# A change to a kernel

A Trainium2 kernel in raw Bass. Each change is traced through the code before it is run; then its result is given, and at the end why.

## The inputs

From the reference program:

~~~python
kernel_name = 'mk_macaron_d1_jaxref_r8_3f3598'
~~~

The reference program's inputs, by name, type and shape:

~~~text
L0_attn_x: float32 [2, 1024, 128]
L0_attn_q_w1: float32 [128, 128]
L0_attn_q_b1: float32 [128]
L0_attn_q_w2: float32 [128, 128]
L0_attn_q_b2: float32 [128]
L0_attn_k_w1: float32 [128, 128]
L0_attn_k_b1: float32 [128]
L0_attn_k_w2: float32 [128, 128]
L0_attn_k_b2: float32 [128]
L0_attn_v_w: float32 [128, 128]
L0_attn_v_b: float32 [128]
L0_attn_g_w: float32 [128, 128]
L0_attn_g_b: float32 [128]
L0_attn_p_w: float32 [128, 128]
L0_attn_p_b: float32 [128]
L0_ffn_cn_w1: float32 [128, 128]
L0_ffn_cn_b1: float32 [128]
L0_ffn_cn_w2: float32 [128, 64]
L0_ffn_cn_b2: float32 [64]
L0_ffn_cn_w3: float32 [64, 32]
L0_ffn_cn_b3: float32 [32]
L0_ffn_cn_w4: float32 [32, 1]
L0_ffn_cn_b4: float32 [1]
L0_ffn_gc_w1: float32 [128, 64]
L0_ffn_gc_b1: float32 [64]
L0_ffn_gc_w2: float32 [64, 32]
L0_ffn_gc_b2: float32 [32]
L0_ffn_gc_w3: float32 [32, 1]
L0_ffn_gc_b3: float32 [1]
L0_ffn_adaptive_range: float32 [1]
~~~

## The kernel

This version passes the check below. Parts that the changes do not touch are left out, as marked.

~~~python
import concourse.bass as bass
import concourse.mybir as mybir
from concourse.alu_op_type import AluOpType as ALU
from contextlib import ExitStack
B, N, D, H = 2, 1024, 128, 16
HD = D // H
SLOTS = B * N // D
T = N // SLOTS
GROUPS, GS = 4, SLOTS // 4
GW = GS * D
CYCLES = 3
ITEMS = CYCLES * GROUPS
SCALE = HD ** -0.5
EPS = 1e-5
EXP_TOP = 2.0 ** 60
BASE_COUPLING = 0.1
EARLY = dict(ident=(0, 128), w1=(128, 256), w1t=(256, 384), vec=(384, 400), sel=(400, 402))
# ... lines 18 to 23 stand in the diff
    return max(end for _, end in table.values())
def build(nc, x, early, net, att, rows, out):
    f32, bf16 = mybir.dt.float32, mybir.dt.bfloat16
    ACT = mybir.ActivationFunctionType
    scratch = nc.dram_tensor("x_mid_scratch", (B * N, D), f32).ap()
    with ExitStack() as ctx:
        def sb(name, shape, dt=f32):
            return ctx.enter_context(nc.sbuf_tensor(name, shape, dt))
        def sem(name):
            return ctx.enter_context(nc.semaphore(name))
        early_sb = sb("early_sb", [128, width(EARLY)])
# ... lines 35 to 41 left out
        def A(name):
            return att_sb[:, ATT[name][0]:ATT[name][1]]
        def vec(name, parts=128):
            at = EARLY["vec"][0] + VEC[name]
            return early_sb[0:parts, at:at + 1]
        ident = E("ident")
        derived = sb("derived", [128, 4])
        half_b4, half_gb3, range_07, range_03 = (derived[:, i:i + 1] for i in range(4))
        minus_half = sb("minus_half", [128, GS])
        ones_bf = sb("ones_bf", [128, 128], bf16)
# ... lines 52 to 59 left out
        x_mid = sb("x_mid", [128, SLOTS, D])
        x_att = sb("x_att", [128, SLOTS, D])
        x_out = sb("x_out", [128, SLOTS, D])
        ln = sb("ln", [128, SLOTS, D])
        tln = sb("tln", [128, SLOTS, D])
        lnT = sb("lnT", [128, SLOTS * D])
        pq = sb("pq", [128, SLOTS, 2, D])
        pre = sb("pre", [128, SLOTS, D])
        rot = sb("rot", [128, SLOTS, D])
        token_sum = sb("token_sum", [128, 2, GROUPS, B])
        stats = sb("stats", [128, 3 * GROUPS, GS, 6])
        moments = sb("moments", [128, 3 * GROUPS, GS, 2])
        small = sb("small", [128, 3 * GROUPS, 4, GS])
        h1 = sb("h1", [128, 2, GW])
# ... lines 74 to 80 stand in the diff
        h1q = sb("h1q", [128, B, SLOTS, T])
        h1k = sb("h1k", [128, B, SLOTS, T])
        vT = sb("vT", [128, B, SLOTS, T])
        gate = sb("gate", [128, SLOTS, D])
        qk = sb("qk", [128, 8, GS, D])
        am = sb("am", [128, B, D])
        ai = sb("ai", [128, B, D])
        zr = sb("zr", [128, B, D])
        zi = sb("zi", [128, B, D])
        mix = sb("mix", [128, B, D])
        og = sb("og", [128, H, SLOTS, HD])
        ogT = sb("ogT", [128, H, D])
        bank = [ctx.enter_context(nc.psum_tensor(f"bank{i}", [128, 512], f32)) for i in range(8)]
# ... lines 94 to 105 stand in the diff
            sem(n) for n in ("trans_done", "trans_read", "pq_done", "pq_read"))
        coupling_ready, rot_ready, finish_coef_ready, twisted_ready = (
            sem(n) for n in ("coupling_ready", "rot_ready", "finish_coef_ready", "twisted_ready"))
        pre_ready, l2_done, gelu2_done, l3_done, gelu3_done, l4_done, tanh_done = (
            sem(n) for n in ("pre_ready", "l2_done", "gelu2_done", "l3_done", "gelu3_done", "l4_done", "tanh_done"))
        gf_pe, gf_act, x_mid_ready, x_out_ready = (sem(n) for n in ("gf_pe", "gf_act", "x_mid_ready", "x_out_ready"))
        proj1_done, proj1_read, qk_done, exp_done, clamp_done, log_done, soft_done = (
            sem(n) for n in ("proj1_done", "proj1_read", "qk_done", "exp_done", "clamp_done", "log_done",
                             "soft_done"))
        a_done, am_ready, zsum_done, mix_ready, mixed_done, og_ready, proj_done, x_att_ready = (
            sem(n) for n in ("a_done", "am_ready", "zsum_done", "mix_ready", "mixed_done", "og_ready",
                             "proj_done", "x_att_ready"))
        def use_ln(f, g):
            return 24 * f + (0, 1, 3, 5)[g]
        def use_pre(f, s):
            return 24 * f + ((2, 4, 6, 7)[s] if s < GROUPS else GROUPS + s)
        def use_ln_att(g):
            return 16 + g
        def use_og(hg):
            return 20 + hg
        LN_SRC = [x_in, x_mid, x_att]
        def group(t, g):
            return t[:, GS * g:GS * g + GS]
        block = ctx.enter_context(nc.Block())
        @block.sync
        def _(sp):
# ... lines 132 to 137 left out
            for g in range(GROUPS):
                sp.wait_ge(x_mid_ready, g + 1)
                sp.dma_start(s_v[:, GS * g:GS * g + GS, :], group(x_mid, g)).then_inc(x_mid_stored, 16)
# ... lines 141 to 145 left out
            for g in range(GROUPS):
                sp.wait_ge(x_out_ready, g + 1)
                for b in range(B):
                    dst = out[N * b + GS * T * g:N * b + GS * T * (g + 1), :].rearrange("(h t) f -> t h f", t=T)
                    sp.dma_start(dst, x_out[T * b:T * b + T, GS * g:GS * g + GS, :]).then_inc(out_stored, 16)
            sp.wait_ge(out_stored, 16 * GROUPS * B)
        @block.gpsimd
        def _(pool):
            steps = [0]
            def then(ins):
# ... lines 156 to 211 stand in the diff
            then(nc.gpsimd.tensor_tensor(row_rest[:, :], row_rest[:, :], row_mid[:, :], ALU.subtract))
            then(nc.gpsimd.tensor_scalar(row_pick[:, :], row_hi[:, :], ident[0:3, 0:1], 0.0, ALU.mult, ALU.add))
            then(nc.gpsimd.tensor_scalar(row_part[:, :], row_mid[:, :], ident[0:3, 1:2], 0.0, ALU.mult, ALU.add))
            then(nc.gpsimd.tensor_tensor(row_pick[:, :], row_pick[:, :], row_part[:, :], ALU.add))
            then(nc.gpsimd.tensor_scalar(row_part[:, :], row_rest[:, :], ident[0:3, 2:3], 0.0, ALU.mult, ALU.add))
            nc.gpsimd.tensor_tensor(bias_rows[0:3, :], row_pick[:, :], row_part[:, :],
                                    ALU.add).then_inc(bias_rows_ready, 1)
# ... lines 219 to 233 stand in the diff
        def _(act):
            act.dma_start(early_sb[:, :], early).then_inc(early_loaded, 16)
            act.dma_start(net_sb[:, :], net).then_inc(net_loaded, 16)
            nc.scalar.preload_act_table_set("gelu_and_others")
            def take_transposed(use, dst, func=ACT.Identity, bias=0.0):
                act.wait_ge(trans_done, use + 1)
                nc.scalar.activation(dst, trans_ps[use % 2][:, :], func, bias=bias).then_inc(trans_read, 1)
            def gelu1(f, s):
                n = ITEMS * f + s
                if n >= 2:
                    act.wait_ge(l2_done, n - 1)
                take_transposed(use_pre(f, s), h1[:, n % 2], ACT.Gelu, vec("b1"))
            def gelu2(f, s):
                n = ITEMS * f + s
                act.wait_ge(l2_done, n + 1)
                if n >= 2:
                    act.wait_ge(l3_done, n - 1)
                nc.scalar.activation(h2[:, n % 2], l2_ps[:, 0:GW // 2], ACT.Gelu,
                                     bias=vec("b2")).then_inc(gelu2_done, 1)
            def gelu3(f, s):
                n = ITEMS * f + s
                act.wait_ge(l3_done, n + 1)
                if n >= 2:
                    act.wait_ge(l4_done, n - 1)
                nc.scalar.activation(h3[:, n % 2], l3_ps[:, 0:GW // 4], ACT.Gelu,
                                     bias=vec("b3")).then_inc(gelu3_done, 1)
            def tanh(f, s):
                n = ITEMS * f + s
                act.wait_ge(l4_done, n + 1)
                nc.scalar.activation(tf[:, n], l4_ps[:, 0:GS], ACT.Tanh, bias=half_b4, scale=0.5
                                     ).then_inc(tanh_done, 1)
            def take_ln(f, g):
                act.wait_ge(trans_done, use_ln(f, g) + 1)
                for b in range(B):
                    src = trans_ps[use_ln(f, g) % 2][:, :].rearrange("p (s b t) -> p b s t", s=GS, b=B)[:, b]
# ... lines 269 to 280 stand in the diff
                nc.scalar.activation(dst[:, :, 0:4:3], src[:, :, 2:0:-1], ACT.Identity)
                nc.scalar.activation(dst[:, :, 1:3], src[:, :, 3::-3], ACT.Identity,
                                     scale=-1.0).then_inc(tln_ready, 1)
            def context_step(f, k):
                act.wait_ge(gf_pe, 3 * f + k + 1)
                if k == 0:
                    ins = nc.scalar.activation(gf[0:64, f, 2:4], gf_ps[0:64, 8:10], ACT.Gelu, bias=vec("gc1", 64),
                                               scale=1.0 / N)
                elif k == 1:
                    wide = gf_ps[0:32, 16:18].unsqueeze(2).to_broadcast([32, B, T])
                    ins = nc.scalar.activation(g2x[:, f, :].rearrange("p (b t) -> p b t", b=B), wide, ACT.Gelu,
                                               bias=vec("gc2", 32))
                else:
# ... lines 294 to 340 stand in the diff
                    nc.scalar.activation(e, e, ACT.Ln, bias=1.0).then_inc(log_done, 1)
            nc.scalar.preload_act_table_set("gelu_and_others")
            for hg in range(GROUPS):
                take_transposed(use_og(hg), group(ogT, hg).rearrange("p h e -> p (h e)"))
            ffn(1)
        @block.vector
        def _(dve):
            steps = [0]
            def then(ins):
                steps[0] += 1
                ins.then_inc(dve_step, 1)
                dve.wait_ge(dve_step, steps[0])
            def bn_stats(n):
                layer, g = divmod(n, GROUPS)
                if layer == 0:
                    dve.wait_ge(x_loaded[g], 16)
                else:
                    dve.wait_ge((x_mid_ready, x_att_ready)[layer - 1], g + 1)
                for j in range(GS):
                    last = nc.vector.bn_stats(stats[:, n, j], LN_SRC[layer][:, GS * g + j])
                last.then_inc(stats_ready, 1)
                dve.wait_ge(stats_ready, n + 1)
                for j in range(GS):
                    last = nc.vector.bn_aggr(moments[:, n, j], stats[:, n, j])
                last.then_inc(moments_ready, 1)
            def normalise(g):
                dve.wait_ge(rstd_ready, g + 1)
                for j in range(GS):
                    last = nc.vector.tensor_scalar(ln[:, GS * g + j], x_in[:, GS * g + j],
# ... lines 370 to 387 stand in the diff
                    at = GS * g + j
                    if cycle == 1:
# ... lines 390 to 437 stand in the diff
            def mix_second(b):
                dve.wait_ge(zsum_done, b + 1)
                nc.vector.tensor_scalar(zr[:, b], bank[6 + b][:, D:2 * D], float(D), None, ALU.add)
                dve.wait_ge(am_ready, b + 1)
                then(nc.vector.tensor_tensor(ai[:, b], am[:, b], ident, ALU.add))
                then(nc.vector.reciprocal(zi[:, b], zr[:, b]))
                nc.vector.tensor_tensor(mix[:, b], ai[:, b], zi[:, b], ALU.mult).then_inc(mix_ready, 1)
            dve.wait_ge(att_loaded, 16)
            for n in range(8 + 3):
# ... lines 447 to 453 stand in the diff
                    nc.vector.tensor_scalar(e, e, EXP_TOP, None, ALU.min).then_inc(clamp_done, 1)
                if n == 8:
                    mix_first(0)
                if n == 9:
# ... lines 458 to 460 left out
            for g in range(GROUPS):
                dve.wait_ge(mixed_done, g + 1)
                nc.vector.tensor_tensor(og[:, :, GS * g:GS * g + GS, :].rearrange("p h j n -> p j h n"),
                                        bank[2 + g][:, :].rearrange("p (j h n) -> p j h n", j=GS, h=H),
                                        group(gate, g).rearrange("p j (h n) -> p j h n", h=H),
                                        ALU.mult).then_inc(og_ready, 1)
            dve.wait_ge(x_att_loaded, 16 * B)
            for hg in range(GROUPS):
                dve.wait_ge(proj_done, hg + 1)
# ... lines 470 to 484 stand in the diff
                pe.wait_ge(ln_ready, GROUPS * layer + g + 1)
                transpose_group(use, [ln[:, GS * g + j] for j in range(GS)])
            def products_pq(f, g):
                pe.wait_ge(trans_read, use_ln(f, g) + 1)
                for half in range(2):
                    if f or g:
                        pe.wait_ge(pq_read, 2 * (GROUPS * f + g) + half - 1)
                    for j in range(2):
                        at = D * (GS * g + 2 * half + j)
                        last = nc.tensor.matmul(pq_ps[half][:, 2 * D * j:2 * D * (j + 1)], lnT[:, at:at + D],
                                                early_sb[:, EARLY["w1"][0]:EARLY["w1t"][1]],
                                                start=True, stop=True)
                    last.then_inc(pq_done, 1)
            def transpose_pre(f, s):
                cycle, g = divmod(s, GROUPS)
# ... lines 500 to 509 stand in the diff
                if n:
                    pe.wait_ge(gelu2_done, n)
                if n == ITEMS:
                    pe.wait_ge(x_att_ready, 3)
                for half in range(2):
                    last = nc.tensor.matmul(l2_ps[64 * half:64 * half + 64, 0:GW // 2], W("w2"),
                                            h1[:, n % 2, GW // 2 * half:GW // 2 * (half + 1)],
                                            start=True, stop=True)
                last.then_inc(l2_done, 1)
            def layer3(f, s):
                n = ITEMS * f + s
                pe.wait_ge(gelu2_done, n + 1)
                if n:
                    pe.wait_ge(gelu3_done, n)
                if n == ITEMS:
                    pe.wait_ge(x_att_ready, 4)
                for half in range(2):
                    last = nc.tensor.matmul(l3_ps[64 * half:64 * half + 64, 0:D], W("w3"),
                                            h2[:, n % 2, D * half:D * half + D], start=True, stop=True)
                last.then_inc(l3_done, 1)
            def layer4(f, s):
                n = ITEMS * f + s
                pe.wait_ge(gelu3_done, n + 1)
                if n:
                    pe.wait_ge(tanh_done, n)
                nc.tensor.matmul(l4_ps[:, 0:GS], h3[:, n % 2], W("w4"), start=True, stop=True).then_inc(l4_done, 1)
            def context_step(f, k):
                if k == 0:
                    pe.wait_ge(trans_read, use_ln(f, GROUPS - 1) + 1)
                    for g in range(GROUPS):
                        ins = nc.tensor.matmul(gf_ps[0:64, 8:10], W("gc1"), token_sum[:, f, g],
                                               start=(g == 0), stop=(g == GROUPS - 1))
                else:
                    pe.wait_ge(gf_act, 3 * f + k)
                    if k == 1:
                        ins = nc.tensor.matmul(gf_ps[0:32, 16:18], W("gc2", 64), gf[0:64, f, 2:4],
                                               start=True, stop=True)
                    else:
                        ins = nc.tensor.matmul(gf_ps[:, 24:25], g2x[:, f], W("gc3", 32), start=True, stop=True)
# ... lines 549 to 573 stand in the diff
                                 start=True, stop=False, skip_group_check=True)
                for j, tile in enumerate(tiles):
# ... lines 576 to 597 stand in the diff
                       A("g")).then_inc(proj1_done, 1)
            def softplus_inputs(i):
# ... lines 600 to 612 stand in the diff
                if i == 0:
                    pe.wait_ge(tanh_done, ITEMS)
                for j in range(GS):
                    last = nc.tensor.matmul(bank[6 + b][:, 0:D], qk[:, 2 * i + 1, j], qk[:, 2 * i, j],
                                            start=(u == 0 and j == 0), stop=(u == 1 and j == GS - 1))
                if u == 1:
                    last.then_inc(a_done, 1)
            def z_sum(b):
                pe.wait_ge(am_ready, b + 1)
                nc.tensor.matmul(bank[6 + b][:, D:2 * D], A("ones"), am[:, b], start=True,
# ... lines 623 to 638 stand in the diff
                        last = nc.tensor.matmul(bank[2 + g][T * b:T * b + T, D * j:D * j + D],
                                                vT[:, b, GS * g + j, :], mix[:, b], start=True, stop=True)
                last.then_inc(mixed_done, 1)
            pe.wait_ge(og_ready, GROUPS)
# ... lines 643 to 645 left out
            for hg in range(GROUPS):
                if hg + 1 < GROUPS:
                    transpose_og(hg + 1)
                pe.wait_ge(trans_read, use_og(hg) + 1)
                biased(bank[2 + hg], "p", [ogT[:, GS * hg + j] for j in range(GS)], A("p")).then_inc(proj_done, 1)
            pe.wait_ge(x_att_ready, 2)
# ... lines 652 to 661 left out
    def put(dst, table, name, value, row=0, col=0):
# ... lines 663 to 674 left out
    for name, (value, times) in columns.items():
# ... lines 676 to 688 left out
    rows = np.tile(np.concatenate([a["attn_g_b"], a["attn_q_b2"], a["attn_k_b2"], a["attn_p_b"]])[None], (3, 1))
# ... lines 690 to 698 left out
~~~

## The check

Each version is built for the chip and then run in the instruction-level simulator with its race detector on. The run must end, and the outputs must be finite and agree with the reference within bounds. A version can fail by a data race, a semaphore race, a deadlock, NaN or inf, wrong values, a read of memory that it has not written, or a refusal by the build. The simulator fills memory that was never written with NaN and refuses most reads of bytes that still belong to an earlier tile. The race detector takes semaphore waits and drains, with what follows from them, as order. Queue order serves between TensorE's matmuls and transposes, except in the row-tile case below; on another engine it does not order a compute instruction's write after an earlier compute instruction's read, whatever the distance. It also counts as data races, when nothing orders them, two engines on one PSUM bank and 32-partition quadrant, reads included; two matmuls from different row tiles of one tiling mode into one bank and quadrant; and two Pool instructions in which different Q7 cores both read or both write the same 16 partitions, the cores being counted from each operand's start partition. A wait on an engine's compute instruction covers its earlier compute instructions. Most reads of SBUF or PSUM bytes last written under another tensor's name are refused, padding included.

## Change 1, to the kernel above

~~~diff
--- before.py
+++ after.py
@@ -18,6 +18,7 @@
 NET = dict(w2=(0, 64), w3=(64, 128), w4=(128, 132), gc1=(132, 196), gc2=(196, 228), gc3=(228, 229))
 ATT = dict(q1=(0, 128), k1=(128, 256), v=(256, 384), g=(384, 512), q2=(512, 640), k2=(640, 768),
            p=(768, 896), mask=(896, 1024), ones=(1024, 1152))
+C1, C2, PROD, SUM, AB2, TURN2, BASE, DIR, PART, AB3 = 0, 1, 2, 3, 4, 6, 8, 10, 12, 14
 VEC = dict(b1=0, b2=1, b3=2, q1=3, k1=4, v=5, b4=6, gc1=7, gc2=8, gc3=9, range=10)
 ROWS = dict(g=0, q2=1, k2=2, p=3)
 def width(table):
@@ -74,7 +75,7 @@
         h2 = sb("h2", [128, 2, GW // 2])
         h3 = sb("h3", [128, 2, GW // 4])
         tf = sb("tf", [128, 2 * ITEMS, GS])
-        coef = sb("coef", [128, 2 * GROUPS, 16, GS])
+        coef = sb("coef", [128, 2, 16, GROUPS, GS])
         gf = sb("gf", [128, 2, 8])
         g2x = sb("g2x", [32, 2, 128])
         alpha = sb("alpha", [128, 2])
@@ -94,12 +95,14 @@
         trans_ps = bank[0:2]
         pq_ps = bank[2:4]
         l2_ps, l3_ps, l4_ps, gf_ps = bank[4:8]
+        soft_ps = bank[2:6] + bank[0:2]
         x_loaded = [sem(f"x_loaded{g}") for g in range(GROUPS)]
         early_loaded, net_loaded, att_loaded, rows_loaded = (
             sem(n) for n in ("early_loaded", "net_loaded", "att_loaded", "rows_loaded"))
         x_mid_stored, x_att_loaded, out_stored = (sem(n) for n in ("x_mid_stored", "x_att_loaded", "out_stored"))
-        consts_ready, signs_ready, bias_rows_ready, pool_step, dve_step = (
-            sem(n) for n in ("consts_ready", "signs_ready", "bias_rows_ready", "pool_step", "dve_step"))
+        ones_ready, consts_ready, signs_ready, bias_rows_ready, pool_step, dve_step = (
+            sem(n) for n in ("ones_ready", "consts_ready", "signs_ready", "bias_rows_ready", "pool_step", "dve_step"))
+        alpha_ready, terms_ready, straight_ready = (sem(n) for n in ("alpha_ready", "terms_ready", "straight_ready"))
         stats_ready, moments_ready, rstd_ready, ln_ready, tln_ready = (
             sem(n) for n in ("stats_ready", "moments_ready", "rstd_ready", "ln_ready", "tln_ready"))
         trans_done, trans_read, pq_done, pq_read = (
@@ -156,56 +159,53 @@
                 steps[0] += 1
                 ins.then_inc(pool_step, 1)
                 pool.wait_ge(pool_step, steps[0])
-            def rstd(n, apply):
+            def rstd(n):
                 mv, o = moments[:, n], small[:, n]
                 pool.wait_ge(moments_ready, n + 1)
                 nc.gpsimd.tensor_scalar(o[:, 0], mv[:, :, 0], -1.0, 0.0, ALU.mult, ALU.add)
                 then(nc.gpsimd.tensor_scalar(o[:, 1], mv[:, :, 1], 1.0, EPS, ALU.mult, ALU.add))
                 then(nc.gpsimd.tensor_tensor(o[:, 2], o[:, 1], minus_half[:, :], ALU.pow))
-                ins = nc.gpsimd.tensor_tensor(o[:, 3], o[:, 2], o[:, 0], ALU.mult)
-                ins.then_inc(rstd_ready, 1)
-                if apply:
-                    pool.wait_ge(rstd_ready, n + 1)
-                    layer, g = divmod(n, GROUPS)
-                    for j in range(GS):
-                        last = nc.gpsimd.tensor_scalar(ln[:, GS * g + j], LN_SRC[layer][:, GS * g + j],
-                                                       o[:, 2, j:j + 1], o[:, 3, j:j + 1], ALU.mult, ALU.add)
-                    last.then_inc(ln_ready, 1)
+                nc.gpsimd.tensor_tensor(o[:, 3], o[:, 2], o[:, 0], ALU.mult).then_inc(rstd_ready, 1)
             def rotate(f, g):
-                pool.wait_ge(coupling_ready, ITEMS * f + g + 1)
+                pool.wait_ge(coupling_ready, 2 * GROUPS * f + g + 1)
                 for j in range(GS):
                     at = GS * g + j
-                    last = nc.gpsimd.tensor_scalar(rot[:, at], pq[:, at, 0], coef[:, GROUPS * f + g, 0, j:j + 1],
+                    last = nc.gpsimd.tensor_scalar(rot[:, at], pq[:, at, 0], coef[:, f, C1, g, j:j + 1],
                                                    -1.0, ALU.mult, ALU.mult)
                 then(last)
                 nc.gpsimd.tensor_tensor(group(rot, g), group(rot, g), group(pq, g)[:, :, 1],
                                         ALU.add).then_inc(rot_ready, 1)
+            def finish_terms(f):
+                def rows(first, count=1):
+                    return coef[:, f, first:first + count].rearrange("p r g j -> p r (g j)")
+                pool.wait_ge(coupling_ready, 2 * GROUPS * (f + 1))
+                pool.wait_ge(alpha_ready, f + 1)
+                nc.gpsimd.tensor_tensor(rows(PROD), rows(C1), rows(C2), ALU.mult)
+                then(nc.gpsimd.tensor_tensor(rows(SUM), rows(C1), rows(C2), ALU.add))
+                for row, src, by, plus in ((AB2, PROD, -0.5, 0.5), (AB2 + 1, SUM, 0.5, 0.0),
+                                           (TURN2, SUM, -0.5, 0.0), (TURN2 + 1, PROD, -0.5, 0.5)):
+                    last = nc.gpsimd.tensor_scalar(rows(row), rows(src), by, plus, ALU.mult, ALU.add)
+                then(last)
+                nc.gpsimd.tensor_scalar(rows(DIR, 2), rows(TURN2, 2), range_03, 0.0, ALU.mult, ALU.add)
+                then(nc.gpsimd.tensor_scalar(rows(BASE, 2), rows(TURN2, 2), alpha[:, f:f + 1], 0.0,
+                                             ALU.mult, ALU.add))
+                nc.gpsimd.tensor_tensor(rows(BASE, 2), rows(BASE, 2), rows(AB2, 2),
+                                        ALU.add).then_inc(terms_ready, 1)
             def scale_twisted(f, g):
                 pool.wait_ge(tln_ready, GROUPS * f + g + 1)
                 pool.wait_ge(finish_coef_ready, GROUPS * f + g + 1)
                 for j in range(GS):
                     t = tln[:, GS * g + j]
-                    last = nc.gpsimd.tensor_scalar(t, t, coef[:, GROUPS * f + g, 12, j:j + 1], 0.0,
+                    last = nc.gpsimd.tensor_scalar(t, t, coef[:, f, AB3 + 1, g, j:j + 1], 0.0,
                                                    ALU.mult, ALU.add)
                 last.then_inc(twisted_ready, 1)
             nc.gpsimd.memset(minus_half[:, :], -0.5)
-            nc.gpsimd.memset(ones_bf[:, :], 1.0)
+            nc.gpsimd.memset(ones_bf[:, :], 1.0).then_inc(ones_ready, 1)
             then(nc.gpsimd.memset(bias_rows[:, :], 0.0))
-            rstd(0, apply=False)
+            for g in range(GROUPS):
+                rstd(g)
+            pool.wait_ge(rows_loaded, 16)
             pool.wait_ge(early_loaded, 16)
-            pool.wait_ge(rstd_ready, 1)
-            for p in (0, 96):
-                m = early_sb[p:p + 32, EARLY["w1t"][0]:EARLY["w1t"][1]]
-                ins = nc.gpsimd.tensor_scalar(m, m, -1.0, 0.0, ALU.mult, ALU.add)
-                ins.then_inc(signs_ready, 1)
-            pool.wait_ge(signs_ready, 2)
-            nc.gpsimd.tensor_scalar(half_b4, vec("b4"), 0.5, 0.0, ALU.mult, ALU.add)
-            nc.gpsimd.tensor_scalar(half_gb3, vec("gc3"), 0.5, 0.0, ALU.mult, ALU.add)
-            nc.gpsimd.tensor_scalar(range_07, vec("range"), 0.7, 0.0, ALU.mult, ALU.add)
-            nc.gpsimd.tensor_scalar(range_03, vec("range"), 0.3, 0.0, ALU.mult, ALU.add).then_inc(consts_ready, 1)
-            for g in range(1, GROUPS):
-                rstd(g, apply=False)
-            pool.wait_ge(rows_loaded, 16)
             then(nc.gpsimd.tensor_copy(row_hi[:, :], rows_sb[:, :]))
             then(nc.gpsimd.tensor_tensor(row_rest[:, :], rows_sb[:, :], row_hi[:, :], ALU.subtract))
             then(nc.gpsimd.tensor_copy(row_mid[:, :], row_rest[:, :]))
@@ -219,15 +219,17 @@
             pool.wait_ge(bias_rows_ready, 1)
             for g in range(GROUPS):
                 rotate(0, g)
-            for g in range(GROUPS):
-                scale_twisted(0, g)
-                if g >= 1:
-                    rstd(GROUPS + g - 1, apply=True)
-            rstd(2 * GROUPS - 1, apply=True)
-            for g in range(GROUPS):
-                rstd(2 * GROUPS + g, apply=True)
+            finish_terms(0)
+            scale_twisted(0, 0)
+            for g in range(GROUPS):
+                if g + 1 < GROUPS:
+                    scale_twisted(0, g + 1)
+                rstd(GROUPS + g)
+            for g in range(GROUPS):
+                rstd(2 * GROUPS + g)
             for g in range(GROUPS):
                 rotate(1, g)
+            finish_terms(1)
             for g in range(GROUPS):
                 scale_twisted(1, g)
         @block.scalar
@@ -269,12 +271,14 @@
                     dst = lnT[:, GW * g:GW * g + GW].rearrange("p (s b t) -> p b s t", s=GS, b=B)[:, b]
                     last = nc.scalar.activation(dst, src, ACT.Identity, accum_out=token_sum[:, f, g, b:b + 1])
                 last.then_inc(trans_read, 1)
-            def take_pq(f, g):
-                for half in range(2):
-                    act.wait_ge(pq_done, 2 * (GROUPS * f + g) + half + 1)
-                    at = GS * g + 2 * half
-                    nc.scalar.activation(pq[:, at:at + 2].rearrange("p s k e -> p (s k e)"), pq_ps[half][:, :],
-                                         ACT.Identity).then_inc(pq_read, 1)
+            def normalise(n):
+                act.wait_ge(rstd_ready, n + 1)
+                layer, g = divmod(n, GROUPS)
+                act.wait_ge((x_mid_ready, x_att_ready)[layer - 1], g + 1)
+                for j in range(GS):
+                    last = nc.scalar.activation(ln[:, GS * g + j], LN_SRC[layer][:, GS * g + j], ACT.Identity,
+                                                scale=small[:, n, 2, j:j + 1], bias=small[:, n, 3, j:j + 1])
+                last.then_inc(ln_ready, 1)
             def twist(f, g):
                 src = group(ln, g).rearrange("p s (q e) -> p s q e", q=4)
                 dst = group(tln, g).rearrange("p s (q e) -> p s q e", q=4)
@@ -294,47 +298,75 @@
                     ins = nc.scalar.activation(gf[:, f, 6:7], gf_ps[:, 24:25], ACT.Tanh, bias=half_gb3, scale=0.5)
                 ins.then_inc(gf_act, 1)
             def ffn(f):
-                take_ln(f, 0)
-                for k in range(ITEMS + 4):
-                    if k + 1 < GROUPS:
-                        take_ln(f, k + 1)
-                    if k == GROUPS - 1:
-                        context_step(f, 0)
-                    if k < GROUPS:
-                        take_pq(f, k)
-                    if k == GROUPS - 1:
+                for g in range(2):
+                    if f:
+                        normalise(2 * GROUPS + g)
+                for g in range(2):
+                    take_ln(f, g)
+                for k in range(GROUPS):
+                    if k >= 1:
+                        gelu2(f, k - 1)
+                    gelu1(f, k)
+                    if k >= 2:
+                        tanh(f, k - 2)
+                    if k >= 1:
+                        gelu3(f, k - 1)
+                    if k == 2:
                         context_step(f, 1)
-                    if k == GROUPS:
-                        context_step(f, 2)
-                    if 1 <= k < ITEMS + 1:
-                        gelu1(f, k - 1)
-                    if k >= 4:
-                        tanh(f, k - 4)
-                    if 3 <= k < ITEMS + 3:
-                        gelu3(f, k - 3)
-                    if 2 <= k < ITEMS + 2:
-                        gelu2(f, k - 2)
-                    if ITEMS - GROUPS <= k < ITEMS:
-                        twist(f, k - (ITEMS - GROUPS))
+                    if k + 2 < GROUPS:
+                        if f:
+                            normalise(2 * GROUPS + k + 2)
+                        take_ln(f, k + 2)
+                    if k in (1, 2):
+                        context_step(f, 2 * k - 2)
+                gelu1(f, GROUPS)
+                for k in range(GROUPS, ITEMS + 2):
+                    tanh(f, k - 2)
+                    if k < ITEMS + 1:
+                        gelu2(f, k - 1)
+                    if k + 1 < ITEMS:
+                        gelu1(f, k + 1)
+                    if k < ITEMS + 1:
+                        gelu3(f, k - 1)
+                    if GROUPS <= k < 2 * GROUPS:
+                        twist(f, k - GROUPS)
             act.wait_ge(early_loaded, 16)
+            for dst, src, by in ((half_b4, "b4", 0.5), (half_gb3, "gc3", 0.5), (range_07, "range", 0.7),
+                                 (range_03, "range", 0.3)):
+                ins = nc.scalar.activation(dst, vec(src), ACT.Identity, scale=by)
+            ins.then_inc(consts_ready, 1)
+            for p in (0, 96):
+                m = early_sb[p:p + 32, EARLY["w1t"][0]:EARLY["w1t"][1]]
+                ins = nc.scalar.activation(m, m, ACT.Identity, scale=-1.0)
+            ins.then_inc(signs_ready, 1)
             act.wait_ge(consts_ready, 1)
             ffn(0)
-            for g in range(GROUPS):
-                take_transposed(use_ln_att(g), lnT[:, GW * g:GW * g + GW])
-                for i, (dst, bias) in enumerate(((h1q, vec("q1")), (h1k, vec("k1")), (vT, vec("v")), (gate, 0.0))):
-                    act.wait_ge(proj1_done, 4 * g + i + 1)
-                    if i == 3:
-                        d, src = group(dst, g).rearrange("p s e -> p (s e)"), bank[2 + i][:, :]
-                    else:
-                        d = dst[:, :, GS * g:GS * g + GS, :].rearrange("p b s t -> p s b t")
-                        src = bank[2 + i][:, :].rearrange("p (s b t) -> p s b t", s=GS, b=B)
-                    nc.scalar.activation(d, src, ACT.Gelu, bias=bias).then_inc(proj1_read, 1)
+            def take_proj1(g, i):
+                dst, bias = ((h1q, vec("q1")), (h1k, vec("k1")), (vT, vec("v")), (gate, 0.0))[i]
+                act.wait_ge(proj1_done, 4 * g + i + 1)
+                if i == 3:
+                    d, src = group(dst, g).rearrange("p s e -> p (s e)"), bank[2 + i][:, :]
+                else:
+                    d = dst[:, :, GS * g:GS * g + GS, :].rearrange("p b s t -> p s b t")
+                    src = bank[2 + i][:, :].rearrange("p (s b t) -> p s b t", s=GS, b=B)
+                nc.scalar.activation(d, src, ACT.Gelu, bias=bias).then_inc(proj1_read, 1)
+            normalise(GROUPS)
+            take_transposed(use_ln_att(0), lnT[:, 0:GW])
+            for g in range(GROUPS):
+                take_proj1(g, 0)
+                if g + 1 < GROUPS:
+                    normalise(GROUPS + g + 1)
+                take_proj1(g, 1)
+                take_proj1(g, 2)
+                if g + 1 < GROUPS:
+                    take_transposed(use_ln_att(g + 1), lnT[:, GW * (g + 1):GW * (g + 2)])
+                take_proj1(g, 3)
             nc.scalar.preload_act_table_set("natural_log_exp_and_others")
             for n in range(8 + 2):
                 if n < 8:
                     act.wait_ge(qk_done, n + 1)
                     e = qk[:, n].rearrange("p s e -> p (s e)")
-                    nc.scalar.activation(e, bank[2 + n % 4][:, :], ACT.Exp).then_inc(exp_done, 1)
+                    nc.scalar.activation(e, soft_ps[n % 6][:, :], ACT.Exp).then_inc(exp_done, 1)
                 if n >= 2:
                     act.wait_ge(clamp_done, n - 1)
                     e = qk[:, n - 2].rearrange("p s e -> p (s e)")
@@ -370,18 +402,18 @@
                                                    small[:, g, 2, j:j + 1], small[:, g, 3, j:j + 1],
                                                    ALU.mult, ALU.add)
                 last.then_inc(ln_ready, 1)
-            def cf(f, g, a, b=None):
-                c = coef[:, GROUPS * f + g]
-                return c[:, a] if b is None else c[:, a:b]
-            def coupling(f, s):
-                n = ITEMS * f + s
-                dve.wait_ge(tanh_done, n + 1)
-                nc.vector.tensor_scalar(cf(f, s % GROUPS, s // GROUPS), tf[:, n], range_03, alpha[:, f:f + 1],
-                                        ALU.mult, ALU.add).then_inc(coupling_ready, 1)
-                dve.wait_ge(coupling_ready, n + 1)
+            def take_pq(f, g):
+                for half in range(2):
+                    dve.wait_ge(pq_done, 2 * (GROUPS * f + g) + half + 1)
+                    at = GS * g + 2 * half
+                    nc.vector.tensor_copy(pq[:, at:at + 2].rearrange("p s k e -> p (s k e)"),
+                                          pq_ps[half][:, :]).then_inc(pq_read, 1)
             def update(f, s):
                 cycle, g = divmod(s, GROUPS)
-                coupling(f, s - GROUPS)
+                dve.wait_ge(tanh_done, ITEMS * f + s - GROUPS + 1)
+                nc.vector.tensor_scalar(coef[:, f, C1 + cycle - 1, g], tf[:, ITEMS * f + s - GROUPS], range_03,
+                                        alpha[:, f:f + 1], ALU.mult, ALU.add).then_inc(coupling_ready, 1)
+                dve.wait_ge(coupling_ready, 2 * GROUPS * f + s - GROUPS + 1)
                 if cycle == 2:
                     dve.wait_ge(rot_ready, GROUPS * f + g + 1)
                 for j in range(GS):
@@ -390,48 +422,59 @@
                         turn, base = pq[:, at, 1], pq[:, at, 0]
                     else:
                         turn, base = rot[:, at], pre[:, at]
-                    last = nc.vector.scalar_tensor_tensor(
-                        pre[:, at], turn, cf(f, g, cycle - 1)[:, j:j + 1], base, ALU.mult, ALU.add)
-                last.then_inc(pre_ready, 1)
-                if cycle == 2:
-                    nc.vector.tensor_tensor(cf(f, g, 3), cf(f, g, 0), cf(f, g, 1), ALU.mult)
-                    then(nc.vector.tensor_tensor(cf(f, g, 4), cf(f, g, 0), cf(f, g, 1), ALU.add))
-                    for row, src, by, plus in ((5, 3, -0.5, 0.5), (8, 3, -0.5, 0.5), (6, 4, 0.5, 0.0),
-                                               (7, 4, -0.5, 0.0)):
-                        nc.vector.tensor_scalar(cf(f, g, row), cf(f, g, src), by, plus, ALU.mult, ALU.add)
-            def finish(f, g):
+                    nc.vector.scalar_tensor_tensor(
+                        pre[:, at], turn, coef[:, f, C1 + cycle - 1, g, j:j + 1], base,
+                        ALU.mult, ALU.add).then_inc(pre_ready, 1)
+            def finish_coef(f, g):
+                dve.wait_ge(tanh_done, ITEMS * f + 2 * GROUPS + g + 1)
+                dve.wait_ge(terms_ready, f + 1)
+                t = tf[:, ITEMS * f + 2 * GROUPS + g].unsqueeze(1).to_broadcast([128, 2, GS])
+                then(nc.vector.tensor_tensor(coef[:, f, PART:PART + 2, g], coef[:, f, DIR:DIR + 2, g], t,
+                                             ALU.mult))
+                nc.vector.tensor_tensor(coef[:, f, AB3:AB3 + 2, g], coef[:, f, PART:PART + 2, g],
+                                        coef[:, f, BASE:BASE + 2, g], ALU.add).then_inc(finish_coef_ready, 1)
+            def finish_straight(f, g):
                 src, dst = ((x_in, x_mid), (x_att, x_out))[f]
-                coupling(f, 2 * GROUPS + g)
-                c3 = cf(f, g, 2).unsqueeze(1).to_broadcast([128, 2, GS])
-                then(nc.vector.tensor_tensor(cf(f, g, 9, 11), cf(f, g, 7, 9), c3, ALU.mult))
-                nc.vector.tensor_tensor(cf(f, g, 11, 13), cf(f, g, 5, 7), cf(f, g, 9, 11),
-                                        ALU.add).then_inc(finish_coef_ready, 1)
                 dve.wait_ge(finish_coef_ready, GROUPS * f + g + 1)
                 for j in range(GS):
                     at = GS * g + j
                     last = nc.vector.scalar_tensor_tensor(
-                        dst[:, at], ln[:, at], cf(f, g, 11)[:, j:j + 1], src[:, at], ALU.mult, ALU.add)
-                then(last)
+                        dst[:, at], ln[:, at], coef[:, f, AB3, g, j:j + 1], src[:, at], ALU.mult, ALU.add)
+                last.then_inc(straight_ready, 1)
+            def finish_twisted(f, g):
+                dst = (x_mid, x_out)[f]
+                dve.wait_ge(straight_ready, GROUPS * f + g + 1)
                 dve.wait_ge(twisted_ready, GROUPS * f + g + 1)
                 nc.vector.tensor_tensor(group(dst, g), group(dst, g), group(tln, g),
                                         ALU.add).then_inc((x_mid_ready, x_out_ready)[f], 1)
             def ffn_cycles(f):
                 dve.wait_ge(consts_ready, 1)
                 dve.wait_ge(gf_act, 3 * f + 3)
-                then(nc.vector.tensor_scalar(alpha[:, f:f + 1], gf[:, f, 6:7], range_07, BASE_COUPLING,
-                                             ALU.mult, ALU.add))
+                nc.vector.tensor_scalar(alpha[:, f:f + 1], gf[:, f, 6:7], range_07, BASE_COUPLING,
+                                        ALU.mult, ALU.add).then_inc(alpha_ready, 1)
+                dve.wait_ge(alpha_ready, f + 1)
                 for s in range(GROUPS, ITEMS):
                     update(f, s)
+                finish_coef(f, 0)
+                finish_straight(f, 0)
+                for g in range(GROUPS):
+                    if g + 1 < GROUPS:
+                        finish_coef(f, g + 1)
+                        finish_straight(f, g + 1)
+                    finish_twisted(f, g)
+                    if f == 0:
+                        bn_stats(GROUPS + g)
             bn_stats(0)
             bn_stats(1)
             for g in range(GROUPS):
                 normalise(g)
                 if g + 2 < GROUPS:
                     bn_stats(g + 2)
+                if g == 2:
+                    take_pq(0, 0)
+            for g in range(1, GROUPS):
+                take_pq(0, g)
             ffn_cycles(0)
-            for g in range(GROUPS):
-                finish(0, g)
-                bn_stats(GROUPS + g)
             def mix_first(b):
                 dve.wait_ge(a_done, b + 1)
                 nc.vector.tensor_tensor(am[:, b], bank[6 + b][:, 0:D], A("mask"), ALU.mult).then_inc(am_ready, 1)
@@ -447,7 +490,7 @@
                 if n >= 3:
                     dve.wait_ge(log_done, n - 2)
                     e = qk[:, n - 3].rearrange("p s e -> p (s e)")
-                    nc.vector.tensor_tensor(e, e, bank[2 + (n - 3) % 4][:, :], ALU.max).then_inc(soft_done, 1)
+                    nc.vector.tensor_tensor(e, e, soft_ps[(n - 3) % 6][:, :], ALU.max).then_inc(soft_done, 1)
                 if n < 8:
                     dve.wait_ge(exp_done, n + 1)
                     e = qk[:, n].rearrange("p s e -> p (s e)")
@@ -470,15 +513,20 @@
                 r = group(x_att, hg).rearrange("p h e -> p (h e)")
                 nc.vector.tensor_tensor(r, bank[2 + hg][:, :], r, ALU.add).then_inc(x_att_ready, 1)
                 bn_stats(2 * GROUPS + hg)
+            for g in range(GROUPS):
+                take_pq(1, g)
             ffn_cycles(1)
-            for g in range(GROUPS):
-                finish(1, g)
         @block.tensor
         def _(pe):
-            def transpose_group(use, tiles):
+            def keep_warm(free_bank, times):
+                for _ in range(times):
+                    nc.tensor.matmul(free_bank[:, 0:128], ones_bf[:, :], ones_bf[:, :], start=True, stop=True)
+            def transpose_group(use, tiles, first_ready=None):
                 if use >= 2:
                     pe.wait_ge(trans_read, use - 1)
                 for j, tile in enumerate(tiles):
+                    if first_ready is not None:
+                        pe.wait_ge(pre_ready, first_ready + j)
                     last = nc.tensor.transpose(trans_ps[use % 2][:, D * j:D * j + D], tile, ident)
                 last.then_inc(trans_done, 1)
             def transpose_ln(layer, g, use):
@@ -500,10 +548,10 @@
                 if cycle == 0:
                     pe.wait_ge(pq_read, 2 * (GROUPS * f + g) + 2)
                     tiles = [pq[:, GS * g + j, 0] for j in range(GS)]
+                    transpose_group(use_pre(f, s), tiles)
                 else:
-                    pe.wait_ge(pre_ready, 2 * GROUPS * f + s - GROUPS + 1)
                     tiles = [pre[:, GS * g + j] for j in range(GS)]
-                transpose_group(use_pre(f, s), tiles)
+                    transpose_group(use_pre(f, s), tiles, first_ready=GS * (2 * GROUPS * f + s - GROUPS) + 1)
             def layer2(f, s):
                 n = ITEMS * f + s
                 pe.wait_ge(trans_read, use_pre(f, s) + 1)
@@ -549,25 +597,32 @@
                 ins.then_inc(gf_pe, 1)
             def ffn(f):
                 transpose_ln(2 * f, 0, use_ln(f, 0))
-                for k in range(ITEMS + 4):
+                transpose_ln(2 * f, 1, use_ln(f, 1))
+                products_pq(f, 0)
+                for k in range(GROUPS):
+                    transpose_pre(f, k)
+                    if k >= 2:
+                        layer4(f, k - 2)
+                    if k >= 1:
+                        layer3(f, k - 1)
+                    if k == 2:
+                        context_step(f, 1)
+                    if k + 2 < GROUPS:
+                        transpose_ln(2 * f, k + 2, use_ln(f, k + 2))
                     if k + 1 < GROUPS:
-                        transpose_ln(2 * f, k + 1, use_ln(f, k + 1))
-                    if k == GROUPS - 1:
-                        context_step(f, 0)
-                    if k < GROUPS:
-                        products_pq(f, k)
-                    if k == GROUPS - 1:
-                        context_step(f, 1)
-                    if k == GROUPS:
-                        context_step(f, 2)
-                    if 1 <= k < ITEMS + 1:
-                        transpose_pre(f, k - 1)
-                    if k >= 4:
-                        layer4(f, k - 4)
-                    if 3 <= k < ITEMS + 3:
-                        layer3(f, k - 3)
-                    if 2 <= k < ITEMS + 2:
-                        layer2(f, k - 2)
+                        products_pq(f, k + 1)
+                    if k in (1, 2):
+                        context_step(f, 2 * k - 2)
+                    layer2(f, k)
+                transpose_pre(f, GROUPS)
+                for k in range(GROUPS, ITEMS + 2):
+                    if k < ITEMS + 1:
+                        layer3(f, k - 1)
+                    layer4(f, k - 2)
+                    if k < ITEMS:
+                        layer2(f, k)
+                    if k + 1 < ITEMS:
+                        transpose_pre(f, k + 1)
             def biased(dst, row, tiles, weights):
                 bias = bias_rows[:, D * ROWS[row]:D * ROWS[row] + D].unsqueeze(1).to_broadcast([128, GS, D])
                 nc.tensor.matmul(dst[:, :].rearrange("p (j e) -> p j e", j=GS), ones_bf[:, :], bias,
@@ -576,22 +631,26 @@
                     last = nc.tensor.matmul(dst[:, D * j:D * j + D], tile, weights, start=False,
                                             stop=(j == GS - 1), skip_group_check=True)
                 return last
+            pe.wait_ge(ones_ready, 1)
+            keep_warm(gf_ps, 50)
             pe.wait_ge(early_loaded, 16)
             pe.wait_ge(net_loaded, 16)
-            pe.wait_ge(signs_ready, 2)
+            pe.wait_ge(signs_ready, 1)
             ffn(0)
             pe.wait_ge(gelu2_done, ITEMS)
             pe.wait_ge(gelu3_done, ITEMS)
             pe.wait_ge(att_loaded, 16)
             pe.wait_ge(bias_rows_ready, 1)
-            for g in range(GROUPS):
-                transpose_ln(1, g, use_ln_att(g))
+            transpose_ln(1, 0, use_ln_att(0))
+            for g in range(GROUPS):
                 pe.wait_ge(trans_read, use_ln_att(g) + 1)
                 for i, name in enumerate(("q1", "k1", "v")):
                     if g:
                         pe.wait_ge(proj1_read, 4 * (g - 1) + i + 1)
                     nc.tensor.matmul(bank[2 + i][:, :], A(name), lnT[:, GW * g:GW * g + GW],
                                      start=True, stop=True).then_inc(proj1_done, 1)
+                if g + 1 < GROUPS:
+                    transpose_ln(1, g + 1, use_ln_att(g + 1))
                 if g:
                     pe.wait_ge(proj1_read, 4 * g)
                 biased(bank[5], "g", [lnT[:, D * (GS * g + j):D * (GS * g + j + 1)] for j in range(GS)],
@@ -600,13 +659,15 @@
                 b, u = divmod(i, 2)
                 for x_, (h, row) in enumerate(((h1q, "q2"), (h1k, "k2"))):
                     n = 2 * i + x_
-                    if i < 2:
+                    if i == 2:
+                        pe.wait_ge(trans_read, use_ln_att(GROUPS - 1) + 1)
+                    elif i < 2:
                         pe.wait_ge(proj1_read, 4 * (GROUPS - 1) + n + 1)
                     else:
-                        pe.wait_ge(soft_done, n - 3)
+                        pe.wait_ge(soft_done, n - 5)
                     tiles = [h[:, b, 8 * u + 2 * j:8 * u + 2 * j + 2, :].rearrange("p s t -> p (s t)")
                              for j in range(GS)]
-                    biased(bank[2 + n % 4], row, tiles, A(row)).then_inc(qk_done, 1)
+                    biased(soft_ps[n % 6], row, tiles, A(row)).then_inc(qk_done, 1)
             def product_qk(i):
                 b, u = divmod(i, 2)
                 pe.wait_ge(soft_done, 2 * i + 2)
@@ -623,16 +684,16 @@
                                  stop=True).then_inc(zsum_done, 1)
             softplus_inputs(0)
             softplus_inputs(1)
+            softplus_inputs(2)
             product_qk(0)
-            softplus_inputs(2)
+            softplus_inputs(3)
             product_qk(1)
-            softplus_inputs(3)
             z_sum(0)
             product_qk(2)
             product_qk(3)
             z_sum(1)
             for g in range(GROUPS):
-                pe.wait_ge(soft_done, 4 + g + 1)
+                pe.wait_ge(soft_done, 8)
                 pe.wait_ge(mix_ready, B)
                 for j in range(GS):
                     for b in range(B):
~~~

### Trace

1. Hunks in order.
- Constants C1..AB3 name coef rows 0 to 15. `coef` goes from [128, 8, 16, 4] to [128, 2, 16, 4, 4], with the same bytes.
- `soft_ps` = banks 2,3,4,5,0,1. New semaphores: ones_ready, alpha_ready, terms_ready, straight_ready.
- Pool: `rstd` loses apply; `finish_terms` is new; signs and consts move to ScalarE.
- ScalarE: `normalise(n)` is new, `take_pq` leaves, `ffn` and the projection loop are reordered, Exp reads `soft_ps`.
- VectorE: `take_pq` arrives; `update` increments pre_ready per tile; finish is split in three.
- TensorE: `keep_warm`, per-tile pre_ready waits, reordered `ffn`, attention prefetch, six softplus banks.

2. Transposition order against use numbers. use_pre(0,0..3)=2,4,6,7; use_ln=0,1,3,5. TensorE in `ffn`: ln0 (0), ln1 (1), pre0 (2), ln2 (3; k=0), pre1 (4), ln3 (5; k=1), pre2 (6), pre3 (7), pre4 (8) and onward. ScalarE: take_ln 0,1, gelu1(0) (2), take_ln 2 (3), gelu1(1) (4), take_ln 3 (5), gelu1(2), gelu1(3), gelu1(4). Both sequences count up in step. f=1 starts at 24; attention uses 16..19 and og 20..23 lie between 15 and 24. They agree.

3. Deadlock at the head of `ffn(0)`? TensorE: pre0 waits pq_read>=2, from VectorE take_pq(0,0), issued after normalise(2), which needs rstd_ready 3 from Pool. Pool runs rstd(0..3), needing moments_ready 4. VectorE runs bn_stats 0,1, norm0, bn2, norm1, bn3, norm2, take_pq(0,0). None of these needs TensorE before pq_done. products_pq(0,0) waits trans_read>=1, given by take_ln. signs_ready is now incremented once on ScalarE, and TensorE waits 1. Closes.

4. TensorE and ScalarE loops in the first four trips.
- k=0: PE pre0, ln2 (trans_read>=2), products_pq(1) (trans_read>=2; pq_read>=1 and 2), layer2(0). ACT gelu1(0), take_ln(2). layer2(0) needs trans_read>=3, met by gelu1(0).
- k=1: PE pre1 waits pq_read 4 and trans_read>=3; layer3(0) waits gelu2_done>=1. ACT gelu2(0) (l2_done 1), gelu1(1), gelu3(0) (l3_done 1), take_ln(3). PE then ln3 (trans_read>=4), products_pq(2) waits trans_read>=use_ln 3 +1=4, context_step(0) waits trans_read>=6, from take_ln(3), which ACT reaches with ln3 done. ACT then context_step(0). layer2(1) waits gelu2_done>=1. Fine.
- k=2: PE pre2 (pq_read 6), layer4(0) waits gelu3_done 1, layer3(1) waits gelu2_done 2 and gelu3_done 1, context 1 waits gf_act 1. ACT gelu2(1), gelu1(2), tanh(0), gelu3(1), context 1, context 2. PE context 1, products_pq(3), context 2, layer2(2). Fine.
- k=3: PE pre3, layer4(1), layer3(2), layer2(3). ACT gelu2(2), gelu1(3), tanh(1), gelu3(2). Fine.
- k=4..13: before it PE pre4 waits trans_read>=7 and pre_ready. ACT gelu1(4) waits trans_done 9. VectorE update 4 needs tanh_done 1 and gf_act 3, both already issued by ACT. PE k=4: layer3(3), layer4(2), layer2(4), pre5. ACT tanh(2), gelu2(3), gelu1(5), gelu3(3).

5. ACT at k=4 places gelu1(5) before gelu3(3). Does the cycle close? gelu1(5) waits trans_done 10, from PE pre5, which follows layer3(3) (gelu2(3), earlier on ACT; gelu3_done 3), layer4(2) (gelu3_done 3, k=3), layer2(4) (gelu1(4); gelu2_done>=4). But tanh(2) waits l4_done 3, and layer4(2) follows layer3(3), which waits gelu2_done>=4, i.e. gelu2(3). On ACT, tanh(2) at k=4 precedes gelu2(3). PE k=4 order is layer3(k-1)=layer3(3), then layer4(2).
layer3(f,s): `pe.wait_ge(gelu2_done, n + 1)`, n=3, so 4. gelu2(3) is the fourth gelu2: gelu2(0),(1),(2) were issued at k=1,2,3, and gelu2(3) at k=4 after tanh(2). tanh(2) is not in ACT's k=3, where tanh(1) stands. layer4(2) is not in PE's k=3 either, where layer4(1) stands. So PE waits for gelu2_done 4, ACT waits for l4_done 3.

6. Are the branches read correctly? PE second loop: `if k < ITEMS + 1: layer3(f, k - 1)` then `layer4(f, k - 2)`. ACT second loop: `tanh(f, k - 2)` first, then `gelu2(f, k - 1)`. ACT's tanh body: `act.wait_ge(l4_done, n + 1)` with n=2, hence 3. l4_done is incremented only by layer4, whose third call is layer4(0,2). The queue of one engine blocks at a wait, so PE never issues layer4(2), and ACT never issues gelu2(3). In the first loop PE has layer4(k-2) before layer3(k-1), and ACT has gelu2(k-1) first, so no such cross exists there. No other writer of gelu2_done or l4_done is printed. The two waits hold each other on every schedule.

7. `coef` views: C1=0 with cycle-1 gives rows 0 and 1; rows 6,7 TURN2, 10,11 DIR, 12,13 PART, 14,15 AB3 do not overlap. `finish_terms` waits coupling_ready 8, and update increments it 8 times per f. The products (r g j merged) are contiguous 16-element rows. Sound.

8. pre_ready per tile: update s raises 4; layer use waits 4*(8f+s-4)+1+j, and the last is 4*(8f+s-4)+4. Agrees.

9. `keep_warm(gf_ps, 50)` writes bank 7 before any reader, and ones_bf is ready by ones_ready. Softplus: n=4,5 use banks 0,1 after trans_read 20, n=6 and 7 wait soft_done 1 and 2 for banks 2,3. Mixed waits soft_done 8. These close. ScalarE's in-place negation writes w1t after early_loaded; Pool reads ident columns of early_sb, which are other bytes.

10. Forecast: Pool, VectorE and the start of `ffn(0)` run. At k=4 TensorE stands at gelu2_done>=4 and ScalarE at l4_done>=3, each needing an instruction queued behind the other's wait. This is certain and early; no race was found in the steps before that point. The expected failure is a deadlock.

Verdict before the run: it deadlocks (chance of passing: 3 in 100).

### Result

The version deadlocked.

~~~text
DeadlockException: Deadlock detected!
simulate(): machine quiescent with 27 timeline(s) still parked — deadlock:
  core 0 I-1431: parked on SemWait { wait: SyncWait { sync_type: semaphore, id: 135, ant_name: Some("gelu2_done"), wait_mode: sem_ge_imm, wait_value: Some(4), wait_reg: None }, receive_overhead_ns: 12 }
  core 0 I-151: parked on SemWait { wait: SyncWait { sync_type: semaphore, id: 129, ant_name: Some("coupling_ready"), wait_mode: sem_ge_imm, wait_value: Some(3), wait_reg: None }, receive_overhead_ns: 35 }
  core 0 I-387: parked on SemWait { wait: SyncWait { sync_type: semaphore, id: 138, ant_name: Some("l4_done"), wait_mode: sem_ge_imm, wait_value: Some(3), wait_reg: None }, receive_overhead_ns: 8 }
[cut]
~~~

## Trying a fix

Steps 5 and 6 found it: gelu2_done 4 is TensorE's layer3(0,3), l4_done 3 is ScalarE's tanh(0,2). Pool's coupling_ready 3, in rotate(0,2), follows from the missing third tanh. layer4 must precede layer3, as in the first loop; its inputs are one trip old.

~~~diff
--- before.py
+++ after.py
@@ -617,7 +617,7 @@
                 transpose_pre(f, GROUPS)
                 for k in range(GROUPS, ITEMS + 2):
+                    layer4(f, k - 2)
                     if k < ITEMS + 1:
                         layer3(f, k - 1)
-                    layer4(f, k - 2)
                     if k < ITEMS:
                         layer2(f, k)
~~~

layer4(k-2) needs gelu3_done k-1 and tanh_done k-2, both from ScalarE's previous trip, so tanh(k-2) is released and gelu2(k-1) follows. gelu1(k+1) needs transpose_pre(k+1), whose update rests on tanh(k-3). Each layer keeps its waits and its own PSUM bank, so the swap adds no race. The remaining risk is a fault in the later attention, finish or second-ffn parts that the early stop hid; their waits and counts recount cleanly where printed. Chance of passing: 88 in 100.

The patched version passed the check.

The run confirms that the swap ends the deadlock and that the later parts pass in the simulator; it was not run on a chip. The patch cures the fault, adds no wait and keeps the change. "layer4 must precede layer3" is too strong: moving `gelu2(f, k - 1)` before `tanh(f, k - 2)` on ScalarE would break the same cycle, by the printed orders; that version was not run. No other printed place needs mending.

## Why change 1 failed

The deciding rule comes from the code: each engine stops at its own wait, so two waits whose producers each stand behind the other never end. Before the change, TensorE issued `layer4(f, k - 4)` ahead of `layer3(f, k - 3)`, and the gelu2 that this layer3 needed came from ScalarE's previous trip.

A chip would hang too, since the waits are unsatisfiable; the Trainium skill's page on debugging hangs lists an unsatisfiable set of semaphore waits as a cause.

The trace in hindsight. Steps 5 and 6 decided it, and they hold: they checked that each producer is queued behind the other wait. The doubt raised in step 5 about gelu1(5) standing before gelu3(3) led to the real cross but is not itself a cycle: the patched version keeps that order and passes. The failing run does not reach the code of steps 7 to 9 that runs later. The patched version keeps those lines, so it supports their closure in the simulator.

To carry over. When calls are reordered within a software pipeline, write the order of each engine involved for the first trip of each loop and for each trip where a branch changes, and check that no wait's producer is queued behind a wait which needs, directly or through other engines, an instruction that comes after the first wait on its own engine.
